# A change to a kernel

A Trainium2 kernel in Tile for eight cores. Each change is traced through the code before it is run; then its result is given, and at the end why.

## The inputs

From the reference program:

~~~python
kernel_name = 'mk_flamingo_gated_d1_seqx_r2_3d3e7c'
~~~

The reference program's inputs, by name, type and shape, before any split over the cores:

~~~text
x: bfloat16 [8, 224, 1024]
ctx_2048: bfloat16 [8, 750, 1024]
g_xattn: bfloat16 [1]
g_ffn: bfloat16 [1]
L0_xattn_Wq: bfloat16 [1024, 1024]
L0_xattn_Wk: bfloat16 [1024, 1024]
L0_xattn_Wv: bfloat16 [1024, 1024]
L0_ffn_w1: bfloat16 [2816, 1024]
L0_ffn_w2: bfloat16 [2816, 1024]
L0_ffn_w3: bfloat16 [1024, 2816]
~~~

## The kernel

This version passes the check below.

~~~python
import math
from concourse import bass, mybir
from concourse.masks import make_identity
F32 = mybir.dt.float32
BF = mybir.dt.bfloat16
ALU = mybir.AluOpType
ACT = mybir.ActivationFunctionType
AX = mybir.AxisListType
ET = mybir.EngineType
GROUPS = [list(range(8))]
CORES = ("core_a", "core_b", "hbm")
def input_shard_spec():
    return {
        "x": (CORES, None, None),
        "ctx_2048": (CORES, None, None),
        "L0_xattn_Wq": (None, CORES),
        "L0_xattn_Wk": (None, CORES),
        "L0_xattn_Wv": (None, CORES),
        "L0_ffn_w1": (None, CORES),
        "L0_ffn_w2": (None, CORES),
        "L0_ffn_w3": (CORES, None),
    }
D = 1024
T = 224
M = 750
H = 32
NT = 22
QT = (0, 96)
NEARLY = 3
def kernel(tc, ins, outs):
    nc = tc.nc
    with tc.manual_schedule(engines={ET.PE, ET.Activation, ET.DVE, ET.SP, ET.Pool}):
        _body(tc, nc, ins, outs[0])
def _body(tc, nc, ins, out):
    x, ctx = ins["x"], ins["ctx_2048"]
    wg = [nc.dram_tensor(f"wg{i}", [8, 128, NT * 128], BF) for i in range(3)]
    def hold(inst, on):
        tc.add_manual_dep(
            inst.ins, on.ins.name,
            mybir.DependencyInfo(mybir.DependencyClass.Sync, mybir.DependencyReason.DATA), reason="order",
        )
    def copy(eng, o, i):
        if eng is nc.scalar:
            return nc.scalar.copy(out=o, in_=i)
        return eng.tensor_copy(out=o, in_=i)
    from contextlib import ExitStack
    es = ExitStack()
    with es:
        keep = es.enter_context(tc.sbuf_pool(name="keep", bufs=1))
        ident = keep.tile([128, 128], BF, name="ident")
        xt = keep.tile([128, 2, D], BF, name="xt")
        x1 = keep.tile([128, 2, D], F32, name="x1")
        xnT = keep.tile([128, 8, T], BF, name="xnT")
        gates = keep.tile([128, 2], F32, name="gates")
        sums = keep.tile([128, 2, H], F32, name="sums")
        st1 = keep.tile([128, 2, 2, 6], F32, name="st1")
        st2 = keep.tile([128, 2, 8, 6], F32, name="st2")
        blk = keep.tile([128, 128], BF, name="blk")
        cst = keep.tile([128, 3], F32, name="cst")
        ones_c = keep.tile([128, 128], F32, name="ones_c")
        th = keep.tile([128, 3, 2], F32, name="th")
        wc_early = [[keep.tile([128, 8, 256], BF, name=f"we{c}_{i}") for i in range(2)] for c in range(NEARLY)]
        ps_ctx = tc.psum_pool(name="ps", bufs=1)
        ps = ps_ctx.__enter__()
        att_ctx = tc.sbuf_pool(name="att", bufs=1)
        att = att_ctx.__enter__()
        ctxT = att.tile([128, 8, 768], BF, name="ctxT")
        wKa = att.tile([128, 8, 512], BF, name="wKa")
        wKb = att.tile([128, 8, 512], BF, name="wKb")
        wQ = att.tile([128, 8, D], BF, name="wQ")
        wV = att.tile([128, 8, D], BF, name="wV")
        kT = att.tile([128, 8, 768], BF, name="kT")
        qT = att.tile([128, 8, T], BF, name="qT")
        vA = att.tile([128, 6, H, 33], BF, name="vA")
        wraw = [att.tile([128, 8, 128], BF, name=f"wraw{i}") for i in range(3)]
        wTa = att.tile([128, 512], BF, name="wTa")
        wTb = att.tile([128, 512], BF, name="wTb")
        wTq = att.tile([128, D], BF, name="wTq")
        wTv = att.tile([128, D], BF, name="wTv")
        fr = [att.tile([128, NT, 128], BF, name=f"fr{i}") for i in range(3)]
        wT = fr
        g2 = att.tile([128, 2], BF, name="g2")
        ld_ctx = tc.sbuf_pool(name="ld", bufs=1)
        ld = ld_ctx.__enter__()
        cn = ld.tile([128, 6, D], BF, name="cn")
        wkv = ins["L0_xattn_Wk"][:, :].rearrange("(t p) d -> p t d", p=128)
        c3 = ctx[0, 0:640, :].rearrange("(t p) d -> p t d", p=128)
        nc.sync.dma_start(out=wraw[0][:, 0:4, :], in_=wkv[:, 0:4, :])
        nc.sync.dma_start(out=cn[:, 0:2, :], in_=c3[:, 0:2, :])
        nc.sync.dma_start(out=cn[:, 2:4, :], in_=c3[:, 2:4, :])
        nc.sync.dma_start(out=cn[:, 4, :], in_=c3[:, 4, :])
        nc.sync.dma_start(out=cn[0:110, 5, :], in_=ctx[0, 640:750, :])
        nc.sync.dma_start(out=wraw[0][:, 4:8, :], in_=wkv[:, 4:8, :])
        make_identity(nc, ident[:])
        nc.scalar.preload_act_table_set("natural_log_exp_and_others")
        nc.vector.memset(blk[:], 0.0)
        for i in range(4):
            nc.vector.memset(blk[32 * i : 32 * i + 32, 32 * i : 32 * i + 32], 1.0 / 32)
        for i, v in enumerate((1e-5, 1e-6, 0.0)):
            nc.vector.memset(cst[:, i : i + 1], v)
        nc.vector.memset(ones_c[:], 1.0)
        nc.vector.memset(ctxT[:, :, M:768], 0.0)
        nc.vector.memset(kT[:, :, M:768], 0.0)
        nc.vector.memset(vA[:, :, :, 32:33], 1.0)
        def transposes(src_list, kp=128):
            p = ps.tile([128, 8, 128], BF, name="tp", tag="pj", bufs=3)
            for j, s in enumerate(src_list):
                nc.tensor.transpose(p[:, j, 0:kp], s, ident[0:kp, 0:kp])
            return p
        def kv_evac(eng, dst, p, n):
            return copy(
                eng, dst.rearrange("p (s c) -> p s c", s=2), p[:, 0:n, :].rearrange("p t (c s) -> p s (t c)", s=2)
            )
        p = transposes([wraw[0][:, j, :] for j in range(4)])
        ev_a = kv_evac(nc.vector, wTa[:], p, 4)
        def tctx(t, eng):
            kp = 128 if t < 5 else 110
            p = transposes([cn[0:kp, t, 128 * j : 128 * j + 128] for j in range(8)], kp)
            copy(eng, ctxT[:, :, 128 * t : 128 * t + kp], p[:, :, 0:kp])
        for t in range(5):
            tctx(t, nc.scalar if t % 2 == 0 else nc.vector)
        p = transposes([wraw[0][:, 4 + j, :] for j in range(4)])
        ev_b = kv_evac(nc.vector, wTb[:], p, 4)
        tctx(5, nc.scalar)
        h = nc.sync.dma_start(out=wraw[1][:], in_=ins["L0_xattn_Wq"][:, :].rearrange("(t p) d -> p t d", p=128))
        hold(h, ev_a)
        nc.sync.dma_start(out=xt[:, 0, :], in_=x[0, 0:128, :])
        nc.sync.dma_start(out=xt[:, 1, :], in_=x[0, 96:224, :])
        nc.sync.dma_start(out=g2[:, 0:1], in_=ins["g_xattn"][None, :].to_broadcast([128, 1]))
        nc.sync.dma_start(out=g2[:, 1:2], in_=ins["g_ffn"][None, :].to_broadcast([128, 1]))
        cc_ctx = tc.collective(replica_groups=GROUPS, shared_outs=[wKa[:], wKb[:], wQ[:], wV[:]], sems=4)
        cc = cc_ctx.__enter__()
        def bcast(i, dst, src):
            inc = cc.remote_dma_broadcast_einops(dst[:], src[:], remote_sem=cc.sems[i], repeat="R p f -> S p R f")
            cc.wait_inc(cc.sems[i], inc, acquire=[dst[:]])
        bcast(0, wKa, wTa)
        bcast(1, wKb, wTb)
        wk = None
        state = dict(n=0, t=10.5)
        queue = []
        def later(lag, fn):
            queue.append((state["n"] + lag, len(queue), fn))
        def flush():
            due = sorted([q for q in queue if q[0] <= state["n"]], key=lambda q: q[:2])
            for q in due:
                queue.remove(q)
            for q in due:
                q[2]()
        mk = {}
        def kv_of(g):
            if g < 4:
                return (wKa if g < 2 else wKb), 128 * (g % 2), 256
            return wV, 128 * (g - 4), 512
        def norm_tail(raw, sq, dst, n, key):
            def f1():
                p2 = ps.tile([128, 512], F32, name="p2", tag="pj", bufs=3)
                nc.tensor.matmul(p2[:, 0:n], lhsT=blk[:], rhs=sq, start=True, stop=True)
                r = wk.tile([128, 375], F32, name="rr", tag="rr", bufs=2)
                nc.scalar.activation(out=r[:, 0:n], in_=p2[:, 0:n], func=ACT.Ln, bias=cst[:, 1:2])
                nc.scalar.activation(out=r[:, 0:n], in_=r[:, 0:n], func=ACT.Exp, scale=-0.5)
                def f2():
                    nc.vector.tensor_tensor(out=dst, in0=raw, in1=r[:, 0:n], op=ALU.mult)
                    mk[key] = state["t"] + 0.6
                later(1, f2)
            later(1, f1)
        def K(g, hf):
            w, o, _ = kv_of(g)
            c0 = 375 * hf
            p = ps.tile([128, 512], F32, name="pp", tag="pj", bufs=3)
            for dt in range(8):
                nc.tensor.matmul(
                    p[:, 0:375], lhsT=w[:, dt, o : o + 128], rhs=ctxT[:, dt, c0 : c0 + 375], start=dt == 0, stop=dt == 7
                )
            raw = wk.tile([128, 375], BF, name="raw", tag="raw", bufs=4)
            nc.vector.tensor_copy(out=raw[:], in_=p[:, 0:375])
            sq = wk.tile([128, 375], BF, name="sq", tag="sq", bufs=4)
            nc.vector.tensor_tensor(out=sq[:], in0=raw[:], in1=raw[:], op=ALU.mult)
            norm_tail(raw[:], sq[:], kT[:, g, c0 : c0 + 375], 375, ("k", g, hf))
        def Q(g):
            p = ps.tile([128, 512], F32, name="pq", tag="pj", bufs=3)
            for dt in range(8):
                nc.tensor.matmul(
                    p[:, 0:T], lhsT=wQ[:, dt, 128 * g : 128 * g + 128], rhs=xnT[:, dt, :], start=dt == 0, stop=dt == 7
                )
            raw = wk.tile([128, 375], BF, name="qraw", tag="raw", bufs=4)
            nc.vector.tensor_copy(out=raw[:, 0:T], in_=p[:, 0:T])
            sq = wk.tile([128, 375], BF, name="qsq", tag="sq", bufs=4)
            nc.vector.tensor_tensor(out=sq[:, 0:T], in0=raw[:, 0:T], in1=raw[:, 0:T], op=ALU.mult)
            norm_tail(raw[:, 0:T], sq[:, 0:T], qT[:, g, :], T, ("q", g))
        def V(j, k2):
            w, _, s = kv_of(2 * j)
            o = s + 256 * (j - 2 if j >= 2 else 0)
            for kt in (2 * k2, 2 * k2 + 1):
                p = ps.tile([128, 512], F32, name="pv", tag="pj", bufs=3)
                for dt in range(8):
                    nc.tensor.matmul(
                        p[:, 0:256], lhsT=ctxT[:, dt, 128 * kt : 128 * kt + 128], rhs=w[:, dt, o : o + 256],
                        start=dt == 0, stop=dt == 7,
                    )
                nc.vector.tensor_copy(
                    out=vA[:, kt, 8 * j : 8 * j + 8, 0:32], in_=p[:, 0:256].rearrange("p (h c) -> p h c", c=32)
                )
            mk[("v", j, k2)] = state["t"] + 2.5
        Ps = {}
        def S(g, kp):
            if kp == 0:
                Ps[g] = wk.tile([128, 4, 6, T], BF, name="P", tag="P", bufs=3)
            s = ps.tile([128, 4, 512], F32, name="s", tag="s", bufs=1)
            for j in range(2):
                kt = 2 * kp + j
                for i in range(4):
                    nc.tensor.matmul(
                        s[:, i, T * j : T * j + T],
                        lhsT=kT[32 * i : 32 * i + 32, g, 128 * kt : 128 * kt + 128],
                        rhs=qT[32 * i : 32 * i + 32, g, :],
                        start=True, stop=True, tile_position=(32 * i, 0),
                    )
            nc.scalar.activation(
                out=Ps[g][:, :, 2 * kp : 2 * kp + 2, :].rearrange("p i t q -> p i (t q)"),
                in_=s[:, :, 0 : 2 * T], func=ACT.Exp, scale=32.0**-0.5,
            )
        def AV(g):
            P = Ps[g]
            o = ps.tile([128, 2, 4, 64], F32, name="o", tag="av", bufs=1)
            for q in range(2):
                for i in range(4):
                    for kt in range(6):
                        kp = 128 if kt < 5 else 110
                        nc.tensor.matmul(
                            o[:, q, i, 0:33],
                            lhsT=P[0:kp, i, kt, QT[q] : QT[q] + 128],
                            rhs=vA[0:kp, kt, 4 * g + i, :],
                            start=kt == 0, stop=kt == 5,
                        )
            def epi():
                sm = sums[:, :, 4 * g : 4 * g + 4]
                nc.vector.tensor_copy(out=sm, in_=o[:, :, :, 32])
                rg = wk.tile([128, 2, 4], F32, name="rg", tag="rg", bufs=2)
                nc.vector.reciprocal(out=rg[:], in_=sm)
                nc.vector.tensor_scalar(out=rg[:], in0=rg[:], scalar1=gates[:, 0:1], scalar2=None, op0=ALU.mult)
                tmp = wk.tile([128, 2, 4, 32], F32, name="tmp", tag="tmp", bufs=2)
                nc.vector.tensor_tensor(
                    out=tmp[:], in0=o[:, :, :, 0:32], in1=rg[:].unsqueeze(3).to_broadcast([128, 2, 4, 32]), op=ALU.mult
                )
                nc.vector.tensor_tensor(
                    out=x1[:, :, 128 * g : 128 * g + 128],
                    in0=tmp[:].rearrange("p q i c -> p q (i c)"),
                    in1=xt[:, :, 128 * g : 128 * g + 128], op=ALU.add,
                )
                for q in range(2):
                    nc.vector.bn_stats(out=st2[:, q, g, :], in_=x1[:, q, 128 * g : 128 * g + 128])
            if g == 7:
                epi()
            else:
                later(1, epi)
        def ln_stats(src, stats, pool):
            mv = pool.tile([128, 2, 2], F32, name="mv", tag="mv", bufs=1)
            rs = pool.tile([128, 2], F32, name="rs", tag="rs", bufs=1)
            xn = pool.tile([128, 2, D], BF, name="xn", tag="xn", bufs=1)
            for q in range(2):
                nc.vector.bn_aggr(out=mv[:, q, :], in_=stats[:, q, :, :].rearrange("p a b -> p (a b)"))
            nc.scalar.activation(out=rs[:], in_=mv[:, :, 1], func=ACT.Ln, bias=cst[:, 0:1])
            nc.scalar.activation(out=rs[:], in_=rs[:], func=ACT.Exp, scale=-0.5)
            for q in range(2):
                nc.vector.tensor_scalar(
                    out=xn[:, q, :], in0=src[:, q, :], scalar1=mv[:, q, 0:1], scalar2=rs[:, q : q + 1],
                    op0=ALU.subtract, op1=ALU.mult,
                )
            return xn
        def ln_T(xn, q):
            o0, c0 = ((0, 0), (32, 128))[q]
            p = transposes([xn[:, q, 128 * j : 128 * j + 128] for j in range(8)])
            copy((nc.vector, nc.scalar)[q], xnT[:, :, c0 : c0 + 128 - o0], p[:, :, o0:128])
        def tq():
            p = transposes([wraw[1][:, j, :] for j in range(8)])
            copy(nc.scalar, wTq[:], p[:].rearrange("p t o -> p (t o)"))
            bcast(2, wQ, wTq)
            for i, nm in enumerate(["L0_ffn_w1", "L0_ffn_w2"]):
                h = nc.sync.dma_start(out=fr[i][:], in_=ins[nm][:, :].rearrange("(t p) d -> p t d", p=128))
                if i == 0:
                    hold(h, cc.triggers[2])
            nc.sync.dma_start(out=fr[2][:], in_=ins["L0_ffn_w3"][:, :].rearrange("p (t h) -> p t h", h=128))
            nc.sync.dma_start(out=wraw[2][:], in_=ins["L0_xattn_Wv"][:, :].rearrange("(t p) d -> p t d", p=128))
        def gate():
            ge = att.tile([128, 2], F32, name="ge")
            nc.scalar.activation(out=ge[:], in_=g2[:], func=ACT.Exp, scale=2.0)
            nc.vector.tensor_scalar(out=ge[:], in0=ge[:], scalar1=1.0, scalar2=None, op0=ALU.add)
            nc.vector.reciprocal(out=ge[:], in_=ge[:])
            nc.vector.tensor_scalar(out=gates[:], in0=ge[:], scalar1=-2.0, scalar2=1.0, op0=ALU.mult, op1=ALU.add)
        lnx = {}
        def ln1():
            for q in range(2):
                for c in range(2):
                    nc.vector.bn_stats(out=st1[:, q, c, :], in_=xt[:, q, 512 * c : 512 * c + 512])
            lnx["xn"] = ln_stats(xt, st1, wk)
            gate()
        def tx():
            ln_T(lnx["xn"], 0)
            ln_T(lnx["xn"], 1)
        def tv():
            p = transposes([wraw[2][:, j, :] for j in range(8)])
            kv_evac(nc.vector, wTv[:], p, 8)
            bcast(3, wV, wTv)
            cc_ctx.__exit__(None, None, None)
        def fT(i, t0):
            n = min(8, NT - t0)
            p = transposes([fr[i][:, t0 + k, :] for k in range(n)])
            copy(nc.vector, wT[i][:, t0 : t0 + n, :], p[:, 0:n, :])
        def gsum():
            part = att.tile([128, 8], F32, name="part")
            nc.vector.memset(part[:, 6:8], 0.0)
            for i in range(3):
                for c in range(2):
                    junk = wk.tile([128, 11, 128], BF, name="junk", tag="qa", bufs=1)
                    nc.scalar.activation(
                        out=junk[:], in_=fr[i][:, 11 * c : 11 * c + 11, :], func=ACT.Abs,
                        accum_out=part[:, 2 * i + c : 2 * i + c + 1],
                    )
            def g1():
                pg = ps.tile([128, 512], F32, name="pg", tag="pj", bufs=3)
                nc.tensor.matmul(pg[0:1, 0:8], lhsT=ones_c[:, 0:1], rhs=part[:], start=True, stop=True)
                gp = keep.tile([1, 8], F32, name="gp")
                nc.vector.tensor_copy(out=gp[:], in_=pg[0:1, 0:8])
                gall = keep.tile([1, 8, 8], F32, name="gall")
                with tc.collective(replica_groups=GROUPS, shared_outs=[gall[:]], sems=1, stream="g") as c2:
                    inc = c2.remote_dma_broadcast_einops(
                        gall[:], gp[:], remote_sem=c2.sems[0], repeat="R p f -> S p R f"
                    )
                    c2.wait_inc(c2.sems[0], inc, acquire=[gall[:]])
                def g2_():
                    gs = keep.tile([1, 4], F32, name="gs")
                    nc.vector.tensor_reduce(out=gs[:], in_=gall[:].rearrange("p r (f c) -> p f r c", c=2), axis=AX.XY, op=ALU.add)
                    pg2 = ps.tile([128, 512], F32, name="pg2", tag="pj", bufs=3)
                    nc.tensor.matmul(pg2[:, 0:4], lhsT=ones_c[0:1, :], rhs=gs[:], start=True, stop=True)
                    gsb = keep.tile([128, 3], F32, name="gsb")
                    nc.vector.tensor_scalar(
                        out=gsb[:], in0=pg2[:, 0:3], scalar1=1.0 / (2816 * 1024), scalar2=1e-8, op0=ALU.mult, op1=ALU.add
                    )
                    for s, v in ((0, 0.5), (1, -0.5)):
                        nc.vector.tensor_scalar(out=th[:, :, s], in0=gsb[:], scalar1=v, scalar2=None, op0=ALU.mult)
                later(3, g2_)
            later(2, g1)
        fcc = {}
        def quant(i, c):
            v = wT[i][:, 11 * c : 11 * c + 11, :]
            a = wk.tile([128, 11, 128], BF, name="qa", tag="qa", bufs=1)
            nc.vector.tensor_scalar(out=a[:], in0=v, scalar1=th[:, i, 1:2], scalar2=None, op0=ALU.is_lt)
            nc.vector.tensor_scalar(out=v, in0=v, scalar1=th[:, i, 0:1], scalar2=None, op0=ALU.is_gt)
            nc.vector.tensor_tensor(out=v, in0=v, in1=a[:], op=ALU.subtract)
            if c == 1:
                if not fcc:
                    fcc["ctx"] = tc.collective(replica_groups=GROUPS, shared_outs=[w[:] for w in wg], sems=3, stream="g")
                    fcc["cc"] = fcc["ctx"].__enter__()
                c3_ = fcc["cc"]
                inc = c3_.remote_dma_broadcast_einops(
                    wg[i][:, :, :], wT[i][:].rearrange("p t f -> p (t f)"), remote_sem=c3_.sems[i], repeat="R p f -> S R p f"
                )
                c3_.wait_inc(c3_.sems[i], inc, acquire=[wg[i][:, :, :]])
                if i == 2:
                    fcc["ctx"].__exit__(None, None, None)
                if i == 1:
                    for cq in range(NEARLY):
                        load_w12(wc_early[cq], cq)
        def load_w12(tiles, c):
            for i in range(2):
                nc.sync.dma_start(
                    out=tiles[i][:], in_=wg[i][:, :, 256 * c : 256 * c + 256].rearrange("r p f -> p r f")
                )
        ld_ctx.__exit__(None, None, None)
        wk_ctx = tc.sbuf_pool(name="wk", bufs=1, reuse_waits="tile")
        wk = wk_ctx.__enter__()
        Kc, Qc, Vc = 1.54, 0.92, 2.1
        heavy = [("K", 0, 0), ("K", 0, 1), ("V", 0, 0), ("V", 0, 1), ("V", 0, 2), ("K", 1, 0), ("K", 1, 1),
                 ("Q", 0), ("Q", 1)]
        heavy += [("V", 1, 0), ("V", 1, 1), ("V", 1, 2)]
        for g in (2, 3, 4, 5):
            heavy += [("K", g, 0), ("K", g, 1), ("Q", g)]
        heavy += [("V", 2, 0), ("V", 2, 1), ("V", 2, 2)]
        for g in (6, 7):
            heavy += [("K", g, 0), ("K", g, 1), ("Q", g)]
        heavy += [("V", 3, 0), ("V", 3, 1), ("V", 3, 2)]
        timed = [(12.5, tq, 0.55), (15.5, ln1, 0), (17.5, tx, 1.1)]
        timed += [(30.0, gsum, 0)]
        timed += [(31.0, tv, 0.55)]
        for i in range(3):
            for t0 in (0, 8, 16):
                timed.append((31.5 + 1.5 * (3 * i + t0 / 8), lambda i=i, t0=t0: fT(i, t0), 0.5))
        for i in range(3):
            for c in range(2):
                timed.append((46.0 + 2.5 * (2 * i + c), lambda i=i, c=c: quant(i, c), 0))
        timed.sort(key=lambda z: z[0])
        sq = [(g, kp) for g in range(8) for kp in range(3)]
        avq = list(range(8))
        exp_done = {}
        last_s = [-10.0]
        def run_light():
            t = state["t"]
            while timed and timed[0][0] <= t:
                _, fn, c = timed.pop(0)
                fn()
                state["t"] += c
            t = state["t"]
            if avq:
                g = avq[0]
                if (g, 2) in exp_done and exp_done[(g, 2)] <= t and mk.get(("v", g // 2, 2), 1e9) <= t:
                    AV(g)
                    avq.pop(0)
                    state["t"] += 1.35
            t = state["t"]
            if sq and t >= last_s[0] + 1.95:
                g, kp = sq[0]
                ok = all(mk.get(k, 1e9) <= t for k in (("k", g, 0), ("k", g, 1), ("q", g)))
                ok = ok and (kp > 0 or g < 3 or g - 3 not in avq)
                if ok:
                    S(g, kp)
                    sq.pop(0)
                    last_s[0] = t
                    state["t"] += 0.45
                    exp_done[(g, kp)] = t + 2.6
        for u in heavy:
            if u[0] == "K":
                K(u[1], u[2])
                c = Kc
            elif u[0] == "Q":
                Q(u[1])
                c = Qc
            else:
                V(u[1], u[2])
                c = Vc
            state["t"] += c
            state["n"] += 1
            flush()
            run_light()
        guard = 0
        while queue or sq or avq or timed:
            state["n"] += 1
            state["t"] += 0.5
            flush()
            run_light()
            guard += 1
            assert guard < 500
        xn2 = ln_stats(x1, st2, wk)
        ln_T(xn2, 0)
        ln_T(xn2, 1)
        wk_ctx.__exit__(None, None, None)
        att_ctx.__exit__(None, None, None)
        ps_ctx.__exit__(None, None, None)
        fp = es.enter_context(tc.sbuf_pool(name="ffn", bufs=1, reuse_waits="tile"))
        ps2 = es.enter_context(tc.psum_pool(name="ps2", bufs=1, reuse_waits="tile"))
        hT = fp.tile([128, NT, T], BF, name="hT")
        w3 = fp.tile([128, 8, NT, 128], BF, name="w3")
        wts = dict(enumerate(wc_early))
        for c in range(NEARLY, 11):
            wts[c] = [fp.tile([128, 8, 256], BF, name=f"wc{i}", tag=f"wc{i}", bufs=4) for i in range(2)]
            load_w12(wts[c], c)
            for c2 in ([0, 1, 2, 3] if c == NEARLY else [c]):
                nc.sync.dma_start(
                    out=w3[:, :, 2 * c2 : 2 * c2 + 2, :].rearrange("p r t d -> p r (t d)"),
                    in_=wg[2][:, :, 256 * c2 : 256 * c2 + 256].rearrange("r p f -> p r f"),
                )
        def up(t):
            w = wts[t // 2]
            o = 128 * (t % 2)
            u = ps2.tile([128, 2, T], F32, name="u", tag="u", bufs=4)
            for i in range(2):
                for dt in range(8):
                    nc.tensor.matmul(
                        u[:, i, :], lhsT=w[i][:, dt, o : o + 128], rhs=xnT[:, dt, :], start=dt == 0, stop=dt == 7
                    )
            sg = fp.tile([128, T], F32, name="sg", tag="sg", bufs=3)
            nc.scalar.activation(out=sg[:], in_=u[:, 0, :], func=ACT.Sigmoid)
            nc.vector.tensor_tensor(out=hT[:, t, :], in0=sg[:], in1=u[:, 1, :], op=ALU.mult)
        for t in range(NT):
            up(t)
        gat = [fp.tile([128, 8, 512], BF, name=f"gat{i}") for i in range(4)]
        with tc.collective(replica_groups=GROUPS, shared_outs=[g[:] for g in gat], sems=4) as cc:
            for dc in range(2):
                for q in range(2):
                    i = 2 * dc + q
                    y = ps2.tile([128, 512], F32, name="y", tag="y", bufs=4)
                    for t in range(NT):
                        nc.tensor.matmul(
                            y[:], lhsT=hT[:, t, QT[q] : QT[q] + 128], rhs=w3[:, 4 * dc : 4 * dc + 4, t, :],
                            start=t == 0, stop=t == NT - 1,
                        )
                    obc = fp.tile([128, 512], BF, name="obc", tag=f"obc{i}")
                    nc.vector.scalar_tensor_tensor(
                        out=obc[:], in0=y[:], scalar=gates[:, 1:2],
                        in1=x1[:, q, 512 * dc : 512 * dc + 512], op0=ALU.mult, op1=ALU.add,
                    )
                    inc = cc.remote_dma_broadcast_einops(
                        gat[i][:], obc[:], remote_sem=cc.sems[i], repeat="R p f -> S p R f",
                    )
                    cc.wait_inc(cc.sems[i], inc, acquire=[gat[i][:]])
                    r0, o0 = ((0, 0), (32, 128))[q]
                    nc.sync.dma_start(
                        out=out[:, o0 : o0 + 128 - r0, 512 * dc : 512 * dc + 512].rearrange("b t d -> t b d"),
                        in_=gat[i][r0:128, :, :],
                    )
~~~

## The check

Each version is built for the chip and then run in the instruction-level simulator with its race detector on. The run must end, and the outputs must be finite and agree with the reference within bounds. A version can fail by a data race, a semaphore race, a deadlock, NaN or inf, wrong values, a read of memory that it has not written, or a refusal by the build. The simulator fills memory that was never written with NaN and refuses most reads of bytes that still belong to an earlier tile. Tile gives a tile its slot at its first write; tiles of one tag take their slots in the order in which the code first writes them, while other ready work may be reordered; a deadlock over slots is found when the kernel is built.

## Change 1, to the kernel above

~~~diff
--- before.py
+++ after.py
@@ -27,6 +27,7 @@
 NT = 22
 QT = (0, 96)
 NEARLY = 3
+TG = (44.0, 48.0, 51.0)
 def kernel(tc, ins, outs):
     nc = tc.nc
     with tc.manual_schedule(engines={ET.PE, ET.Activation, ET.DVE, ET.SP, ET.Pool}):
@@ -124,6 +125,7 @@
         tctx(5, nc.scalar)
         h = nc.sync.dma_start(out=wraw[1][:], in_=ins["L0_xattn_Wq"][:, :].rearrange("(t p) d -> p t d", p=128))
         hold(h, ev_a)
+        nc.sync.dma_start(out=wraw[2][:], in_=ins["L0_xattn_Wv"][:, :].rearrange("(t p) d -> p t d", p=128))
         nc.sync.dma_start(out=xt[:, 0, :], in_=x[0, 0:128, :])
         nc.sync.dma_start(out=xt[:, 1, :], in_=x[0, 96:224, :])
         nc.sync.dma_start(out=g2[:, 0:1], in_=ins["g_xattn"][None, :].to_broadcast([128, 1]))
@@ -136,7 +138,7 @@
         bcast(0, wKa, wTa)
         bcast(1, wKb, wTb)
         wk = None
-        state = dict(n=0, t=10.5)
+        state = dict(n=0, t=19.0)
         queue = []
         def later(lag, fn):
             queue.append((state["n"] + lag, len(queue), fn))
@@ -275,12 +277,12 @@
             p = transposes([wraw[1][:, j, :] for j in range(8)])
             copy(nc.scalar, wTq[:], p[:].rearrange("p t o -> p (t o)"))
             bcast(2, wQ, wTq)
+        def ffn_loads():
             for i, nm in enumerate(["L0_ffn_w1", "L0_ffn_w2"]):
                 h = nc.sync.dma_start(out=fr[i][:], in_=ins[nm][:, :].rearrange("(t p) d -> p t d", p=128))
                 if i == 0:
-                    hold(h, cc.triggers[2])
+                    hold(h, cc.triggers[3])
             nc.sync.dma_start(out=fr[2][:], in_=ins["L0_ffn_w3"][:, :].rearrange("p (t h) -> p t h", h=128))
-            nc.sync.dma_start(out=wraw[2][:], in_=ins["L0_xattn_Wv"][:, :].rearrange("(t p) d -> p t d", p=128))
         def gate():
             ge = att.tile([128, 2], F32, name="ge")
             nc.scalar.activation(out=ge[:], in_=g2[:], func=ACT.Exp, scale=2.0)
@@ -301,21 +303,21 @@
             p = transposes([wraw[2][:, j, :] for j in range(8)])
             kv_evac(nc.vector, wTv[:], p, 8)
             bcast(3, wV, wTv)
+            ffn_loads()
             cc_ctx.__exit__(None, None, None)
         def fT(i, t0):
             n = min(8, NT - t0)
             p = transposes([fr[i][:, t0 + k, :] for k in range(n)])
             copy(nc.vector, wT[i][:, t0 : t0 + n, :], p[:, 0:n, :])
-        def gsum():
-            part = att.tile([128, 8], F32, name="part")
-            nc.vector.memset(part[:, 6:8], 0.0)
-            for i in range(3):
-                for c in range(2):
-                    junk = wk.tile([128, 11, 128], BF, name="junk", tag="qa", bufs=1)
-                    nc.scalar.activation(
-                        out=junk[:], in_=fr[i][:, 11 * c : 11 * c + 11, :], func=ACT.Abs,
-                        accum_out=part[:, 2 * i + c : 2 * i + c + 1],
-                    )
+        part = att.tile([128, 8], F32, name="part")
+        nc.vector.memset(part[:, 6:8], 0.0)
+        def gsum(i, c):
+            junk = wk.tile([128, 11, 128], BF, name="junk", tag="qa", bufs=1)
+            nc.scalar.activation(
+                out=junk[:], in_=fr[i][:, 11 * c : 11 * c + 11, :], func=ACT.Abs,
+                accum_out=part[:, 2 * i + c : 2 * i + c + 1],
+            )
+        def gx():
             def g1():
                 pg = ps.tile([128, 512], F32, name="pg", tag="pj", bufs=3)
                 nc.tensor.matmul(pg[0:1, 0:8], lhsT=ones_c[:, 0:1], rhs=part[:], start=True, stop=True)
@@ -338,6 +340,9 @@
                     )
                     for s, v in ((0, 0.5), (1, -0.5)):
                         nc.vector.tensor_scalar(out=th[:, :, s], in0=gsb[:], scalar1=v, scalar2=None, op0=ALU.mult)
+                    for k in range(6):
+                        timed.append((state["t"] + 2.5 * k, lambda k=k: quant(k // 2, k % 2), 0))
+                    timed.sort(key=lambda z: z[0])
                 later(3, g2_)
             later(2, g1)
         fcc = {}
@@ -379,15 +384,14 @@
         for g in (6, 7):
             heavy += [("K", g, 0), ("K", g, 1), ("Q", g)]
         heavy += [("V", 3, 0), ("V", 3, 1), ("V", 3, 2)]
-        timed = [(12.5, tq, 0.55), (15.5, ln1, 0), (17.5, tx, 1.1)]
-        timed += [(30.0, gsum, 0)]
-        timed += [(31.0, tv, 0.55)]
+        timed = [(22.0, tq, 0.55), (24, tv, 0.55), (25, ln1, 0), (28.5, tx, 1.1)]
+        for i in range(3):
+            for c in range(2):
+                timed.append((TG[i] + 2.0 * c, lambda i=i, c=c: gsum(i, c), 0))
+        timed += [(TG[2] + 3.0, gx, 0)]
         for i in range(3):
             for t0 in (0, 8, 16):
-                timed.append((31.5 + 1.5 * (3 * i + t0 / 8), lambda i=i, t0=t0: fT(i, t0), 0.5))
-        for i in range(3):
-            for c in range(2):
-                timed.append((46.0 + 2.5 * (2 * i + c), lambda i=i, c=c: quant(i, c), 0))
+                timed.append((TG[i] + 1.5 * (t0 / 8) + 2.5, lambda i=i, t0=t0: fT(i, t0), 0.5))
         timed.sort(key=lambda z: z[0])
         sq = [(g, kp) for g in range(8) for kp in range(3)]
         avq = list(range(8))
@@ -418,6 +422,7 @@
                     state["t"] += 0.45
                     exp_done[(g, kp)] = t + 2.6
         for u in heavy:
+            state["n"] += 1
             if u[0] == "K":
                 K(u[1], u[2])
                 c = Kc
@@ -428,7 +433,6 @@
                 V(u[1], u[2])
                 c = Vc
             state["t"] += c
-            state["n"] += 1
             flush()
             run_light()
         guard = 0
~~~

### Trace

1. The diff in order.
 - `TG = (44.0, 48.0, 51.0)`: new host-side schedule times.
 - The `wraw[2]` load (Wv) moves onto the SP queue behind the held `wraw[1]` load.
 - `state` starts at `t=19.0` instead of 10.5.
 - `tq` loses the w1, w2, w3 loads. They become `ffn_loads`, held on `cc.triggers[3]` and called in `tv` after `bcast(3, wV, wTv)`.
 - `part` (att pool) and its memset move out of `gsum` to the body. `gsum(i, c)` handles one half matrix (tag `qa`). `gx` queues `g1`.
 - `g2_` appends the six `quant` entries to `timed`.
 - `timed` gets new times for `tq`, `tv`, `ln1`, `tx`, `gsum`, `gx` and `fT`.
 - `state["n"] += 1` moves from after each heavy unit to before it. This affects the lifetimes of tags `raw`, `sq`, `rr`, `pj`.

2. The early `wraw[2]` load. Is anything still using that buffer? The only other accesses are the transposes in `tv`, which follow in code. The SP load ahead of it waits for `ev_a`, a DVE evacuation fed by the first SP load, so the SP queue has no path back to itself. `xt` and `g2` only arrive later.

3. Host time over the first units decides whether `xnT`, `wQ` and `wV` have writers before their readers.
 - K(0,0): 20.54, nothing is due.
 - K(0,1): 22.08, so `tq` runs, giving 22.63.
 - V(0,0): 24.73, so `tv` runs, giving 25.28. It cannot precede `tq`.
 - V(0,1): 27.38, so `ln1` runs.
 - V(0,2): 29.48, so `tx` runs, giving 30.58.
 - K(1,0): 32.12, K(1,1): 33.66, then Q(0).
 V(0,·) reads `wKa`, broadcast before the loop. Q(0) reads `wQ` (acquired by `bcast(2)` in `tq`) and `xnT` (both halves written in `tx`). The first `wV` readers are K(4,0) and V(2,0), far behind `tv`. Every reader has its writer in front of it.

4. `hold(h, cc.triggers[3])`. Does index 3 exist when it is evaluated? `ffn_loads()` stands after `bcast(3, wV, wTv)`, the fourth broadcast; the earlier code took `triggers[2]` right after the third. The name `cc` is still the first collective here, as it is rebound only at the output stage. Can the hold close a cycle? Trigger 3 needs `wTv`, which needs the transposes of `wraw[2]`, whose DMA sits earlier on SP and not behind `h`. The held load is the first write of `fr[0]`. No path returns to it.

5. The moved counter. K(g,hf) calls `later(1, f1)`. Before, `n` rose after the unit, so `f1` ran in the flush of its own unit. Now a unit numbered n queues `f1` for n+1 and `f2` for n+2, so both run one unit later. Do the slots suffice?
 - At unit n+2, `raw` of n, n+1 and n+2 are live, which is three of four. The `raw` reusing a slot comes at n+4, after `f2` of n, on the same DVE stream.
 - `sq` is read by `f1` after unit n+1, so two are live out of four.
 - `rr`: in the flush of n+2, `f1(n+1)` carries queue index 2 in steady state and `f2(n)` index 1, so `f2(n)` reads its slot before the next one is written. Even reversed, two slots hold two tiles.
 - `pj`: the projection tile is released by the `raw` copy in the same unit and `p2` by the Ln in the same `f1`. Transposes release theirs in the same call. Three slots are never outgrown.
 Every slot wait of these tags points to an instruction earlier in the code, so for them the code order is an order in which all engines can proceed.

6. Do S and AV still see finished operands? `mk[key]` is set inside `f2`, after the write to `kT` or `qT`, and S is emitted only when all three keys are set. The delay only postpones S. `epi` is queued from `run_light`, after the increment in both versions; the next flush precedes the next AV, so the single `av` bank is read first. `g - 3 not in avq` still guards the three `P` slots.

7. `gsum` and `fT` share storage, since `wT = fr`.
 - i=0: gsum at 44, 46; fT at 46.5, 48, 49.5.
 - i=1: gsum at 48, 50; fT at 50.5, 52, 53.5.
 - i=2: gsum at 51, 53; fT at 53.5, 55, 56.5.
 `timed` is popped in sorted order, so both sums of a matrix are emitted before its first in-place transpose. ACT read against DVE overwrite is a tracked dependency, and transposing blocks would not alter the total of absolute values anyway. The loads of `fr` were emitted in `tv`. The result is not disturbed.

8. `part`. The memset covers columns 6:8 and the six `accum_out` writes cover 2i+c = 0..5. `gx` at 54.0 sorts behind the last gsum at 53.0, and `g1` comes two counts later, so `ones_c`·`part` reads eight written columns. `junk` writes only the single `qa` slot, and `quant` uses that slot later.

9. `quant` added at run time. Could it run before `th`, or before its `fT`? The append comes after the `th` writes in `g2_`. `g2_` runs five counts after `gx`, in a flush, so `timed` is not being iterated. Its time is at least 54, while fT(0,·) ends at 49.5. quant(1,·) is at least 59 against 53.5, and quant(2,·) at least 64 against 56.5. Sorting keeps that order. The names `timed` and `quant` are bound in the body long before `g2_` is called.

10. Loop end and collectives. While `gx`, `g1` or `g2_` is outstanding, `timed` or `queue` is nonempty, so the final loop cannot leave early. Heavy units alone add about 57 to 19, so most of this falls inside the heavy loop and 500 guard trips are far off. `cc_ctx` exits in `tv`; `c2` opens and closes in `g1`; the `fcc` collective opens in quant(0,1) and closes in quant(2,1). The nesting is unchanged.

11. Space in bytes per partition, rounded to 32. keep: 42,304 + 352 late = 42,656. att: 119,168 + 96 = 119,264. wk: 3072+3072+3008+32256+64+2048+32+32+4096+2816 = 50,496. The sum is 212,416 against about 212,800 (224−16 KiB less a small reserve). No tile is new, so the sum did not grow. `part` now gets its slot while `ld` is open. If that split the free space, about 400 spare bytes would be little, but the printed code already places `ge`, `gp` and `gall` in outer pools with an inner one open. How holes are filled is not printed. PSUM is 3+4+1 = 8 banks, as before.

12. Weighing: no fault was found. The riskiest new accesses are Q(0)'s read of `xnT`, closed by `tx` at 29.48, and the `th` read in `quant`, closed by the append after the `th` writes. A small doubt stays with the placement of `part`. The forecast is a pass.

Verdict before the run: it passes the check (chance of passing: 83 in 100).

### Result

The version passed the check.

## Why change 1 passed

A near version read memory that it had not written, or went out of bounds:

~~~text
concourse.bass_interp.WorkerFailure: Worker process crashed during simulation: 1 (exit code 1), 2 (exit code 1), 3 (exit code 1), 4 (exit code 1), 5 (exit code 1), 6 (exit code 1), 7 (exit code 1), 8 (exit code 1)
Worker 1 raised RuntimeError: Attempt to read data for sbuf tensor wV_127 (id: 28) accessed memory that's uninitialized
(The other workers' errors are in this exception's `raised`, and on stderr.)
~~~

From that version to this one (the hunks that bear on the fault; 4 others are left out):

~~~diff
--- before.py
+++ after.py
@@ -28,5 +28,5 @@
 QT = (0, 96)
 NEARLY = 3
-TG = (38.0, 42.0, 46.0)
+TG = (44.0, 48.0, 51.0)
 def kernel(tc, ins, outs):
     nc = tc.nc
@@ -138,5 +139,5 @@
         bcast(1, wKb, wTb)
         wk = None
-        state = dict(n=0, t=10.5)
+        state = dict(n=0, t=19.0)
         queue = []
         def later(lag, fn):
@@ -380,16 +385,12 @@
             heavy += [("K", g, 0), ("K", g, 1), ("Q", g)]
         heavy += [("V", 3, 0), ("V", 3, 1), ("V", 3, 2)]
-        timed = [(12.5, tq, 0.55), (15.5, ln1, 0), (17.5, tx, 1.1)]
+        timed = [(22.0, tq, 0.55), (24, tv, 0.55), (25, ln1, 0), (28.5, tx, 1.1)]
         for i in range(3):
             for c in range(2):
                 timed.append((TG[i] + 2.0 * c, lambda i=i, c=c: gsum(i, c), 0))
         timed += [(TG[2] + 3.0, gx, 0)]
-        timed += [(TG[2] + 3.5, tv, 0.55)]
         for i in range(3):
             for t0 in (0, 8, 16):
                 timed.append((TG[i] + 1.5 * (t0 / 8) + 2.5, lambda i=i, t0=t0: fT(i, t0), 0.5))
-        for i in range(3):
-            for c in range(2):
-                timed.append((TG[2] + 12.0 + 2.5 * (2 * i + c), lambda i=i, c=c: quant(i, c), 0))
         timed.sort(key=lambda z: z[0])
         sq = [(g, kp) for g in range(8) for kp in range(3)]
~~~

The order most easily broken is that of `bcast(3, wV, wTv)` against the first unit reading `wV`. `kv_of` gives `wV` to every g >= 4, so that unit is `K(4, 0)`. Tile takes dependencies in code order, and by the settled facts `cc.wait_inc(..., acquire=[dst[:]])` executes nothing itself and holds this core's later reads and writes of that buffer; a unit emitted before `tv` has nothing to wait for.

Here `(24, tv, 0.55)` with `t=19.0` closes it. `V(0,0)` brings the time to 24.73, `tv` runs in the following `run_light`, and every `wV` reader is emitted later.

The near version had `(TG[2] + 3.5, tv, 0.55)` with `TG[2]` = 46.0, so 49.5, and `t=10.5`. By its own costs, `Q(3)` ends at 48.10. `run_light` compares against that frozen `t`, so `tv` is not popped, although three `fT` calls and one `S` then lift the time to 50.05. `K(4, 0)` is emitted next, one unit ahead of `tv`. Its matmul reads `wV` never filled, which matches "sbuf tensor wV_127 ... uninitialized". The message names the tensor but not the instruction, so `K(4, 0)` is likely, from the count. The deciding rule comes from the code and the settled facts.

On a chip. No chip run of this version is shown, and a pass in the simulator leaves that open.

The trace in hindsight. The forecast was right. Step 3 decided it: "The first `wV` readers are K(4,0) and V(2,0), far behind `tv`", which is the order the near version broke. Its times recount exactly: 20.54, 22.08, 22.63, 24.73, 25.28, 27.38, 29.48, 30.58. Steps 5, 7 and 9 recount as well, and so do the byte sums of step 11, ending at 212,416 against about 212,800.

Step 12 named `xnT` and `th` as the riskiest accesses and left `wV` out, though step 3 had closed it. The open doubt, where `part` is placed while `ld` is open, is settled for the build by the pass. It rested on hole-filling rules that are not printed.

To carry over. When a kernel emits a broadcast from a timed host-side list, run the host clock up to the first unit that reads the broadcast's destination and check that the broadcast is emitted first, comparing with the time frozen at the start of `run_light`.
